# A change to a kernel

A Trainium2 kernel in raw Bass. Each change is traced through the code before it is run; then its result is given, and at the end why.

## The inputs

From the reference program:

~~~python
kernel_name = 'mk_gps_d2_gnn_r32_1842f0'
~~~

The reference program's inputs, by name, type and shape:

~~~text
x: float32 [625, 1024]
src: int32 [10625]
dst: int32 [10625]
edge_weight: float32 [10625]
L0_gnn_W: float32 [1024, 1024]
L0_mix_gamma1: float32 [1024]
L0_mix_beta1: float32 [1024]
L0_mix_wq: float32 [1024, 16, 64]
L0_mix_wk: float32 [1024, 16, 64]
L0_mix_wv: float32 [1024, 16, 64]
L0_mix_wo: float32 [16, 64, 1024]
L0_mix_w1: float32 [1024, 128]
L0_mix_b1: float32 [128]
L0_mix_w2: float32 [128, 1024]
L0_mix_b2: float32 [1024]
L0_ffn_gate_w: float32 [1024, 8]
L0_ffn_gate_up_w: float32 [8, 1024, 128]
L0_ffn_down_w: float32 [8, 64, 1024]
L1_gnn_rms_w: float32 [1024]
L1_gnn_W_down: float32 [1024, 256]
L1_gnn_Wl: float32 [256, 256]
L1_gnn_Wr: float32 [256, 256]
L1_gnn_att: float32 [4, 64]
L1_gnn_W_up: float32 [256, 1024]
L1_mix_Wq: float32 [1024, 1024]
L1_mix_Wk: float32 [1024, 1024]
L1_mix_Wv: float32 [1024, 1024]
L1_mix_Wo: float32 [1024, 1024]
L1_mix_bo: float32 [1024]
L1_mix_proj: float32 [266, 64]
L1_ffn_gate_w: float32 [16, 1024]
L1_ffn_We1: float32 [16, 511, 1024]
L1_ffn_be1: float32 [16, 511]
L1_ffn_We3: float32 [16, 511, 1024]
L1_ffn_be3: float32 [16, 511]
L1_ffn_We2: float32 [16, 1023, 512]
L1_ffn_be2: float32 [16, 1023]
L1_ffn_Ws1: float32 [1023, 1024]
L1_ffn_bs1: float32 [1023]
L1_ffn_Ws3: float32 [1023, 1024]
L1_ffn_bs3: float32 [1023]
L1_ffn_Ws2: float32 [1023, 1024]
L1_ffn_bs2: float32 [1023]
~~~

## The kernel

This version passes the check below. Parts that the changes do not touch are left out, as marked.

~~~python
from contextlib import ExitStack
import concourse.bass as bass
from concourse import mybir
F32 = mybir.dt.float32
BF16 = mybir.dt.bfloat16
F32R = mybir.dt.float32r
F16 = mybir.dt.float16
I32 = mybir.dt.int32
ACT = mybir.ActivationFunctionType
ALU = mybir.AluOpType
AX = mybir.AxisListType
P = 128
N = 625
T = 5
R = N // T
# ... lines 16 to 19 left out
EB = 85
EDGES = EB * R
M = 266
GH, GD = 4, 64
HID = GH * GD
# ... lines 25 to 28 left out
NBLK = (2 * N + NE1 * (BLK - 1)) // BLK
# ... lines 30 to 35 left out
        self.sem, self.n = sem, 0
    def mark(self, ins, by=1):
        ins.then_inc(self.sem, by)
        self.n += by
        return self.n
# ... lines 41 to 74 left out
    def issue(self, sp, until=None):
# ... lines 76 to 92 left out
def tok(t):
    return slice(t * R, (t + 1) * R)
def gps_kernel(nc, a, out):
    ctx = ExitStack()
    with ctx:
        def sem(name):
            return ctx.enter_context(nc.semaphore(name))
# ... lines 100 to 105 left out
        TABLE_ROWS = P * 3072
        tables_d = [dram(f"table{i}_d", (TABLE_ROWS, 2)) for i in range(2)]
        pairs_d = dram("pairs_d", (N, 2 * N))
        pid_d = dram("pid_d", (1, EDGES))
        xl_d = dram("xl_d", (N, HID))
        xr_d = dram("xr_d", (N, HID))
        score_d = dram("score_d", (TABLE_ROWS, GH))
        xn3_d = dram("xn3_d", (N, D))
        token_d = dram("token_d", (AHEAD * BLK, 2), I32)
        routed_d = dram("routed_d", (2 * N + AHEAD * BLK, D))
# ... lines 116 to 127 left out
        d_filled, d_emptied = sem("d_filled"), sem("d_emptied")
# ... lines 129 to 157 left out
        def after(eng, steps):
            eng.wait_ge(steps.sem, steps.n)
# ... lines 160 to 201 left out
        def pe_keep_busy(pe, n):
            sring.wait_empty(pe)
            for _ in range(n):
                pe.matmul(banks[7][:, 0:P], ones[:], ones[:], start=True, stop=True)
        def pe_transposes(pe, src, chunks=K):
            for k in range(chunks):
                ring = (dring, sring)[k % 2]
                bank = ring.produce(pe)
                for t in range(4):
                    ins = pe.transpose(bank[:, tok(t)], src[:, t, k * P:(k + 1) * P], ident[0:R, 0:R])
                ins.then_inc(ring.filled, 1)
            for g in range(chunks // 4):
                ring = (dring, sring)[g % 2]
                bank = ring.produce(pe)
                for j in range(4):
                    k = 4 * g + j
                    ins = pe.transpose(bank[:, tok(j)], src[:, 4, k * P:(k + 1) * P], ident[0:R, 0:R])
                ins.then_inc(ring.filled, 1)
        def evac_transposes(eng, ring, parity, dst, put, chunks=K, scaled=False):
# ... lines 221 to 223 left out
            for g in range(parity, chunks // 4, 2):
                bank = ring.consume(eng)
                if not scaled:
                    put(dst[:, 4 * g:4 * g + 4, 4 * R:N],
                        bank[:, 0:4 * R].rearrange("p (k r) -> p k r", k=4), 4 * g)\
                        .then_inc(ring.emptied, 1)
                else:
                    for j in range(4):
                        ins = put(dst[:, 4 * g + j, 4 * R:N], bank[:, tok(j)], 4 * g + j)
# ... lines 233 to 236 left out
        def pe_gemm_rows(pe, act_t, halves=2, chunks=K, beside=None):
            for h in range(halves):
                w = wt.take(pe)
                for t in range(T):
                    bank = dring.produce(pe)
                    for k in range(chunks):
                        ins = pe.matmul(bank[0:R, :], act_t[:, k, tok(t)], w[:, k * HALF:(k + 1) * HALF],
# ... lines 244 to 262 left out
        def pe_gemm_slot(pe, act_t, chunks):
            w = wt.take(pe)
            for h in range(2):
                for t in range(T):
                    bank = dring.produce(pe)
                    for k in range(chunks):
                        ins = pe.matmul(bank[0:R, :], act_t[:, k, tok(t)],
# ... lines 270 to 273 left out
        def rows_tiles(v, halves=2):
            for h in range(halves):
                for t in range(T):
                    yield t, slice(h * HALF, (h + 1) * HALF), dring.consume(v)[0:R, :]
        def cols_tiles(eng, halves=2, ring=dring):
            for m in range(4 * halves):
                for at, n in TOKEN_PIECES:
                    yield m, slice(at, at + n), ring.consume(eng)[:, 0:n]
        mid = scope()
        turned_a = sb("turned_a", [P, K, N], scope=mid)
        WIDE = 104
        flat_b = sb("flat_b", [P, T * HEADS * (DH + 1) + WIDE], scope=mid)
        flat_c = sb("flat_c", [P, T * D], scope=mid)
        flat_d = sb("flat_d", [P, T * HEADS * (DH + 1)], scope=mid)
        def as_turned(flat):
            return flat[:, 0:K * N].rearrange("p (k n) -> p k n", n=N)
# ... lines 290 to 294 left out
        CHUNKS, CHUNK = EB // CH_B, CH_B * R
# ... lines 296 to 310 left out
        pid = above(EB)
        pid_move = above(EB)
        edge_sums = above(2 * EB).rearrange("r (b k) -> r b k", k=2)
        edge_at = above(EB).bitcast(I32)
# ... lines 315 to 321 left out
        pairs = lower[0:R, 0:8 * N].rearrange("r (s k c) -> r s k c", s=2, k=2)
        adj_t = lower[0:R, 8 * N:13 * N].rearrange("r (s n) -> r s n", n=N)
# ... lines 324 to 334 left out
        ints, floats = flat_d[:, 0:4 * P].bitcast(I32), flat_d[:, 4 * P:8 * P]
# ... lines 336 to 343 left out
        with nc.Block() as block:
            @block.tensor
            def _(pe):
# ... lines 347 to 370 left out
                for t in range(T):
                    for p0, n in GROUPS:
                        bank = dring.produce(pe)
                        for p in range(p0, p0 + n):
                            ins = pe.matmul(bank[0:R, (p - p0) * PAIR:(p - p0 + 1) * PAIR], q_t[:, p, tok(t)],
# ... lines 376 to 380 left out
                def turn_adjacency(n):
# ... lines 382 to 386 left out
                    for s0, n in ((0, 4), (4, 1)):
                        bank = dring.produce(pe)
                        for j in range(n):
                            ins = pe.transpose(bank[0:R, tok(j)], weights[:, tok(s0 + j)], ident[0:R, 0:R])
                        ins.then_inc(d_filled, 1)
                    pe.wait_ge(d_filled, dring.made)
                    pe.sem_inc(adj_turned, 1)
                pe_gemm_rows(pe, ln1_t, beside=turn_adjacency)
            @block.gpsimd
            def _(pool):
# ... lines 397 to 401 left out
                pool.affine_select(out=ident[:], in_=ident[:], compare_op=ALU.not_equal, fill=1.0, base=0,
                                   pattern=[[-1, P]], channel_multiplier=1).then_inc(consts_made, 1)
                pool.affine_select(out=lower_tri, in_=lower_tri, compare_op=ALU.is_ge, fill=1.0, base=0,
                                   pattern=[[1, R]], channel_multiplier=-1).then_inc(spare_set, 1)
                pool.iota(spare_row.bitcast(I32), [[1, 1]], base=N * N, channel_multiplier=1).then_inc(spare_set, 1)
                pool.wait_ge(tables_clear, 32)
                for b in range(EB):
# ... lines 409 to 417 left out
                    pool.indirect_dma_start(
                        out=tables_d[b % 2], out_offset=bass.IndirectOffsetOnAxis(ap=edge_at[:, b:b + 1], axis=0),
                        in_=edge_sums[:, b, :], in_offset=None, compute_op=ALU.add).then_inc(added[b % 2], 16)
                def load_pairs(t):
                    for k in range(2):
                        pool.dma_start(pairs[:, t % 2, k, :],
                                       tables_d[k][0:N * N, :].rearrange("(d s) k -> d (s k)", s=N)[tok(t), :])\
                            .then_inc(pairs_in[t % 2], 16)
                pool.wait_ge(added[0], 16 * ((EB + 1) // 2))
                pool.wait_ge(added[1], 16 * (EB // 2))
# ... lines 428 to 430 left out
                for t in range(T):
# ... lines 432 to 435 left out
                    pool.dma_start(pairs_d[tok(t), :], pairs[:, t % 2, 0, :]).then_inc(pairs_out, 16)
# ... lines 437 to 440 left out
            def dve_ids(v):
# ... lines 442 to 447 left out
                ids_made.mark(v.tensor_copy(floats[0:EB, 0:2 * P].rearrange(halves, k=2)[:, :, 0:R],
                                            ints[0:EB, 0:2 * P].rearrange(halves, k=2)[:, :, 0:R]))
                step(v.tensor_copy(floats[0:R, 2 * P:].rearrange(halves, k=2)[:, :, 0:EB],
                                   ints[0:R, 2 * P:].rearrange(halves, k=2)[:, :, 0:EB]))
                v.tensor_copy(spare_f, spare_row[0:R, :].bitcast(I32)).then_inc(ids_made.sem, 1)
                ids_made.n += 1
                step(v.scalar_tensor_tensor(out=floats[0:EB, 0:R], in0=floats[0:EB, P:P + R], scalar=float(N),
                                            in1=floats[0:EB, 0:R], op0=ALU.mult, op1=ALU.add))
                step(v.scalar_tensor_tensor(out=pid, in0=floats[0:R, 3 * P:3 * P + EB], scalar=float(N),
                                            in1=floats[0:R, 2 * P:2 * P + EB], op0=ALU.mult, op1=ALU.add))
# ... lines 458 to 484 left out
            def _(v):
# ... lines 486 to 527 left out
                def keep_adjacency(n):
# ... lines 529 to 531 left out
                    v.tensor_copy(adj_t[:, 0:4, tok(t)], dring.consume(v)[0:R, 0:4 * R].rearrange("r (s n) -> r s n", n=R))\
                        .then_inc(d_emptied, 1)
                    v.tensor_copy(adj_t[:, 4, tok(t)], dring.consume(v)[0:R, 0:R]).then_inc(d_emptied, 1)
                dve_add_to_res(v, beside=keep_adjacency)
            @block.scalar
            def _(s):
# ... lines 538 to 545 left out
                s.dma_start(ints[0:EB, 0:R], a["src_rows"]).then_inc(ints_in, 16)
                s.dma_start(ints[0:EB, P:P + R], a["dst_rows"]).then_inc(ints_in, 16)
                s.dma_start(ints[0:R, 2 * P:2 * P + EB], a["src"]).then_inc(ints_in, 16)
                s.dma_start(ints[0:R, 3 * P:3 * P + EB], a["dst"]).then_inc(ints_in, 16)
                s.wait_ge(ids_made.sem, 4)
                s.dma_start(pid_d.rearrange("o (b e) -> (o b) e", e=R), floats[0:EB, 0:R]).then_inc(ids_out, 16)
# ... lines 552 to 564 left out
            def _(sp):
# ... lines 566 to 572 left out
                for table in tables_d:
                    sp.dma_start(table.rearrange("(p n c) k -> p n (c k)", p=P, c=HALF // 2),
# ... lines 575 to 579 left out
        mid_t = eq_buf[:, 0:N]
# ... lines 581 to 590 left out
        tile_order.insert(tile_order.index(("mlp", 2 * T - 1)), ("turn", 0))
        tile_order.append(("turn", 1))
        spare_at = [K * HID + 4 * HID]
# ... lines 594 to 612 left out
        no_edge_set, scores_clear = sem("no_edge_set"), sem("scores_clear")
        HALF_E = NE0 // 2
        gu_marks = {}
        def pe_logits(pe, act_t, gate, ne):
            bank = dring.produce(pe)
            for t in range(T):
                for k in range(K):
                    ins = pe.matmul(bank[0:R, t * GATE_W:(t + 1) * GATE_W], act_t[:, k, tok(t)],
                                    gate[:, k * ne:k * ne + GATE_W], start=(k == 0), stop=(k == K - 1))
            ins.then_inc(d_filled, 1)
        def dve_top2(v, r, ne, call):
# ... lines 624 to 632 left out
            v.sem_inc(router_sem[0], 1)
# ... lines 634 to 658 left out
        down_t = flat_b[:, 0:HID // P * N].rearrange("p (k n) -> p k n", n=N)
        xlr = flat_b[0:R, 2 * N:2 * N + T * 2 * HID].rearrange("r (t c) -> r t c", t=T)
        rms_scaled, xlr_made = sem("rms_scaled"), []
# ... lines 662 to 664 left out
        def pe_turn(pe, src, t, ready):
            pe.wait_ge(normed.sem, ready)
            for g, ring in ((0, dring), (1, sring)):
                bank = ring.produce(pe)
                for j in range(4):
                    ins = pe.transpose(bank[:, tok(j)], src[:, t, (4 * g + j) * P:(4 * g + j + 1) * P], ident[0:R, 0:R])
# ... lines 671 to 674 left out
            pe.wait_ge(s_emptied, mark[1])
        def keep_turned_rows(eng, ring, g, dst, t, copy):
            bank = ring.consume(eng)
            copy(dst[:, 4 * g:4 * g + 4, tok(t)], bank[:, 0:4 * R].rearrange("p (k r) -> p k r", k=4))\
                .then_inc(ring.emptied, 1)
        def dve_tile_var(v, t, eps):
            after(v, dve_step)
            dve_step.mark(v.bn_aggr(mv[:, t, :], stats[:, t, :, :].rearrange("p h s -> p (h s)")))
            after(v, dve_step)
            v.tensor_scalar(var_eps[:, t:t + 1], mv[:, t, 1:2], eps, None, ALU.add).then_inc(ln_var, 1)
            ln_calls[0] += 1
            return ln_calls[0]
        def dve_tile_norm(v, src, dst, t, call):
            v.wait_ge(ln_root, call)
            dve_step.mark(v.reciprocal(rstd[:, t:t + 1], root[:, t:t + 1]))
            after(v, dve_step)
            normed.mark(v.tensor_scalar(dst[:, t, :], src[:, t, :], mv[:, t, 0:1], rstd[:, t:t + 1],
                                        ALU.subtract, ALU.mult))
        def act_tile_root(s, t):
            act_calls[0] += 1
            s.wait_ge(ln_var, act_calls[0])
            s.activation(root[:, t:t + 1], var_eps[:, t:t + 1], ACT.Sqrt).then_inc(ln_root, 1)
# ... lines 697 to 702 stand in the diff
        gat_at = [0]
        def carve(floats, rows=R):
            gat_at[0] += floats
# ... lines 706 to 712 stand in the diff
        lrelu_flat = carve(GB * HID)
        lrelu = lrelu_flat.rearrange("r (b c) -> r b c", b=GB)
        src1_f, dst1_f = lrelu_flat[:, 0:EB], lrelu_flat[:, EB:2 * EB]
        xl_pad = carve(T * GH * P).rearrange("r (s h c) -> r s h c", s=T, h=GH)
        top = carve(T * GH).rearrange("r (t h) -> r t h", h=GH)
        gden = carve(T * GH).rearrange("r (t h) -> r t h", h=GH)
        sq = carve(2 * N, rows=P).rearrange("p (s n) -> p s n", s=2)
        MC = 89
        context = carve(2 * 3 * 2 * (DH + 1), rows=MC).rearrange("p (s c d) -> p s c d", s=2, c=3)
# ... lines 722 to 757 stand in the diff
            after(v, gat_step)
            gat_step.mark(v.tensor_tensor(lrelu, lrelu, att_b.unsqueeze(1).to_broadcast([R, GB, HID]), ALU.mult))
# ... lines 760 to 768 stand in the diff
        neg_q = carve(T * HEADS).rearrange("r (t h) -> r t h", h=HEADS)
        neg_k = carve(T * HEADS).rearrange("r (t h) -> r t h", h=HEADS)
        SEL = 100
        pair_sel = sb("pair_sel", [P, SEL + HEADS - 2], scope=mix)
        kmax = carve(T * HEADS).rearrange("r (t h) -> r t h", h=HEADS)
        assert gat_at[0] <= 3 * 4096
        hmax = sb("hmax", [R, HEADS], scope=mix)
        gmax = sb("gmax", [HEADS, 1], scope=mix)
        gdiag = sb("gdiag", [HEADS, HEADS], scope=mix)
        kf_flat = sb("kf", [R, 2 * M], scope=mix)
        kf = kf_flat[:].rearrange("r (s m) -> r s m", s=2)
        qf_flat = sb("qf", [R, 2 * 3 * MC], scope=mix)
        qf = qf_flat[:].rearrange("r (s m) -> r s m", s=2)
        qf_t = sb("qf_t", [MC, 2, 3, R], scope=mix)
        q_top = sb("q_top", [R, 2, 2], scope=mix)
        row_den = sb("row_den", [R, T], scope=mix)
        eps_ratio = sb("eps_ratio", [P, 1], scope=mix)
        o1 = x_buf[0:R, 0:T * D].rearrange("r (t d) -> r t d", d=D)
        bo = q1_t[0:R, 0:2, 0:HALF]
        scores = ends_flat[:, 0:2 * GH * N].rearrange("r (s n h) -> r s n h", s=2, h=GH)
        counts = [flat[:, 0:2 * N].rearrange("r (n k) -> r n k", k=2) for flat in (lrelu_flat, wring[0:R, 2, 2048:])]
        probs = x_buf[0:R, 0:2 * GH * N].rearrange("r (s h n) -> r s h n", s=2, h=GH)
        probs_t = v1_flat[:, 0:2 * T * GH * R].rearrange("r (s a h d) -> r s a h d", s=2, a=T, h=GH)
        scale_diag = [flat[:, 0:GH * R].rearrange("r (h d) -> r h d", h=GH) for flat in (kf_flat, qf_flat)]
        gat_t = q1_t[:, 6:8, :]
# ... lines 794 to 802 stand in the diff
        CH = ((0, MC), (MC, MC), (2 * MC, M - 2 * MC))
        RATIO, EPS_F = float(M) ** -0.5, 1e-4
        UNITS, Q_LAG = HEADS * T, T
        hs_names = ("k_prod", "k_exp", "k_feat", "k_used", "q_prod", "q_top_made", "q_exp", "q_turned",
                    "q_feat", "q_used", "ctx_copied", "o_copied")
        hsem = {n: sem(n) for n in hs_names}
        score_in = [sem("score_in_0"), sem("score_in_1")]
        count_in = [sem("count_in_0"), sem("count_in_1")]
        TURN_AT = {2: 0, 4: 1, 6: 2, 7: 3, 8: 4}
        ROWS_AT = {4: 0, 6: 1, 7: 2, 8: 3, 9: 4}
        FIND_AT = {2: 2, 4: 3, 6: 4}
        WEIGH_AT = {0: 0, 1: 1, 3: 2, 5: 3, 7: 4}
        tops_made, exps_made, diags_made = sem("tops_made"), sem("exps_made"), sem("diags_made")
        soft = Steps(sem("soft"))
        gat_marks = {}
        with nc.Block() as block:
            @block.tensor
            def _(pe):
                def agg_tile(n):
                    h, t = agg_order[n]
                    bank = dring.produce(pe)
                    for s in range(T):
                        ins = pe.matmul(bank[0:R, :], adj_t[:, s, tok(t)], support[:, s, h * HALF:(h + 1) * HALF],
# ... lines 826 to 841 left out
                for kind, n in tile_order:
# ... lines 843 to 852 left out
                    pe.matmul(bank[0:R, :], mid_t[:, tok(t)], w[:, D + h * HALF:D + (h + 1) * HALF],
# ... lines 854 to 856 left out
                def turn_hidden(t):
                    pe.wait_ge(hidden_done, t + 1)
                    bank = sring.produce(pe)
                    for c in range(4):
                        ins = pe.transpose(bank[:, tok(c)], rows[:, t, c * P:(c + 1) * P], ident[0:R, 0:R])
                    ins.then_inc(s_filled, 1)
                    turned["hidden", t] = sring.made
                for h in range(2):
                    w = wt.take(pe)
                    for t in range(T):
# ... lines 867 to 869 left out
                        for k in range(K):
                            ins = pe.matmul(bank[0:R, :], x_t[:, k, tok(t)], w[:, k * HALF:(k + 1) * HALF],
# ... lines 872 to 888 left out
                for h in range(2):
                    for t in range(T):
# ... lines 891 to 893 left out
                        for k in range(4):
                            ins = pe.matmul(bank[0:R, :], x_t[:, k, tok(t)],
# ... lines 896 to 906 left out
                for n, (at, cols) in enumerate(TOKEN_PIECES):
# ... lines 908 to 910 left out
                    for m in range(2):
                        bank = dring.produce(pe)
                        for k in range(K):
                            ins = pe.matmul(bank[:, 0:cols], w[:, k * HID + m * P:k * HID + (m + 1) * P],
# ... lines 915 to 917 left out
                def ends(h, m):
# ... lines 919 to 921 left out
                    for t in range(T):
                        bank = dring.produce(pe)
                        for side in range(2):
                            for k in range(2):
                                at = K * HID + side * 2 * HID + k * HID
                                ins = pe.matmul(bank[0:R, side * HID:(side + 1) * HID], down_t[:, k, tok(t)],
                                                w[:, at:at + HID], start=(k == 0), stop=(k == 1))
# ... lines 929 to 934 left out
                def key_products(n):
                    pe.wait_ge(s_emptied, keys_made)
                    for u in range(n * KMAX_U, (n + 1) * KMAX_U):
                        h, t, p0 = u // T, u % T, DH * (u // T % 2)
                        bank = dring.produce(pe)
                        pe.matmul(bank[0:R, 0:M], k1_t[p0:p0 + DH, h // 2, tok(t)], proj[p0:p0 + DH, :],
# ... lines 941 to 943 left out
                for side in range(2):
                    bank = dring.produce(pe)
                    for k in range(K):
                        pe.wait_ge(squared.sem, side * K + k + 1)
                        at = HEADS - 2 - 2 * k
                        for t in range(T):
                            ins = pe.matmul(bank[0:R, t * SEL:(t + 1) * SEL], sq[:, k % 2, tok(t)],
# ... lines 951 to 954 left out
                    pe.sem_inc(d_filled, 1)
# ... lines 956 to 963 left out
                for u in range(UNITS + Q_LAG + 3):
                    h, t, p0 = u // T, u % T, DH * (u // T % 2)
                    if u < UNITS:
                        if u >= 1:
                            pe.wait_ge(hsem["k_exp"], u)
                        pe.matmul(banks[0][0:R, 0:M], k1_t[p0:p0 + DH, h // 2, tok(t)], proj[p0:p0 + DH, :],
                                  start=True, stop=True).then_inc(hsem["k_prod"], 1)
                    q = u - Q_LAG
                    if 0 <= q < UNITS:
# ... lines 973 to 975 left out
                        pe.matmul(banks[1 + q % 2][0:R, 0:M], q1_t[p0:p0 + DH, h // 2, tok(t)], proj[p0:p0 + DH, :],
# ... lines 977 to 1018 left out
                def turn_probs(t):
                    pe.wait_ge(diags_made, t + 1)
                    for a in range(T):
                        bank = sring.produce(pe)
                        for h in range(GH):
                            ins = pe.matmul(bank[0:R, tok(h)], probs[:, t % 2, h, tok(a)], scale_diag[t % 2][:, h, :],
# ... lines 1025 to 1027 left out
                def gat_rows(t):
                    pe.wait_ge(s_emptied, gat_marks["turned", t])
                    if t == 0:
                        pe.wait_ge(xl_in, 16 * GH)
                    bank = sring.produce(pe)
                    for pair in range(2):
                        for h in (2 * pair, 2 * pair + 1):
                            for a in range(T):
                                ins = pe.matmul(bank[:, tok(pair)], xl_pad[:, a, h, :], probs_t[:, t % 2, a, h, :],
                                                start=(h % 2 == 0 and a == 0), stop=(h % 2 == 1 and a == T - 1))
                    ins.then_inc(s_filled, 1)
                def attend(n):
                    if n in TURN_AT:
                        turn_probs(TURN_AT[n])
                    if n in ROWS_AT:
                        gat_rows(ROWS_AT[n])
                pe_gemm_rows(pe, k1_t, beside=attend)
                sring.wait_empty(pe)
                pe_gemm_slot(pe, gat_t, 2)
            @block.gpsimd
            def _(pool):
                pool_rank(pool, router, NE0, rank_made)
                pool.memset(no_edge[:], NO_EDGE).then_inc(no_edge_set, 1)
# ... lines 1051 to 1057 stand in the diff
                pool.memset(v1_flat[:, T * HEADS * (DH + 1):], 0.0).then_inc(v1_set, 1)
                pool.memset(pair_sel[:], 0.0).then_inc(v1_set, 1)
                pool.wait_ge(v1_set, 3)
# ... lines 1061 to 1082 stand in the diff
                def add_agg(n):
                    h, t = agg_order[n]
                    half = slice(h * HALF, (h + 1) * HALF)
                    bank = dring.consume(v)[0:R, :]
                    v.wait_ge(x_added[t], 16)
                    dve_step.mark(v.tensor_tensor(res[:, t, half], bank, res[:, t, half], ALU.add))
                    after(v, dve_step)
                    v.sem_inc(d_emptied, 1)
                def copy(o, i):
                    return v.tensor_copy(o, i)
                for n in range(EARLY_AGG):
                    add_agg(n)
                v.wait_ge(bias_in, 32)
                evac_transposes(v, dring, 0, q_t, lambda o, i, k: v.tensor_scalar(
                    o, i, gb[:, 0, k:k + 1], gb[:, 1, k:k + 1], ALU.mult, ALU.add), scaled=True)
                def add_output(n):
                    half = slice(n // T * HALF, (n // T + 1) * HALF)
                    v.wait_ge(mlp_out.sem, n + 1)
                    dve_step.mark(v.tensor_tensor(res[:, n % T, half], res[:, n % T, half], kp[:, n % T, half], ALU.add))
                    after(v, dve_step)
                    dve_half_stats(v, res, n % T, n // T)
                calls = {}
                for kind, n in tile_order:
# ... lines 1106 to 1159 left out
                for k in range(K):
                    part = wring[:, 5, k * HID:(k + 1) * HID]
# ... lines 1162 to 1177 left out
                        keep_turned_rows(v, dring, 0, x1_t, T - 1, copy)
                    for m in range(2):
                        bank = dring.consume(v)
                        v.tensor_copy(down_t[:, m, at:at + cols], bank[:, 0:cols]).then_inc(d_emptied, 1)
                after(v, normed)
                dve_step.mark(v.tensor_tensor(var_eps[:], rstd[:], rstd[:], ALU.mult))
                after(v, dve_step)
                dve_step.mark(v.tensor_tensor(var_eps[:], var_eps[:], mv[:, :, 1], ALU.mult))
                after(v, dve_step)
                v.tensor_scalar(var_eps[:], var_eps[:], 1e-6, None, ALU.add).then_inc(ln_var, 1)
                ln_calls[0] += 1
                v.wait_ge(ln_root, ln_calls[0])
                dve_step.mark(v.reciprocal(rstd[:], root[:]))
                after(v, dve_step)
                for t in range(T):
                    v.tensor_scalar(xlr[:, t, :], dring.consume(v)[0:R, :], rstd[:, t:t + 1], None, ALU.mult)\
                        .then_inc(d_emptied, 1)
                xlr_made.append(dring.taken)
                v.wait_ge(gat_in, 48)
                gat_step.mark(v.tensor_copy(src1_f, src1_i))
                gat_step.mark(v.tensor_copy(dst1_f, dst1_i))
                after(v, gat_step)
                gat_step.mark(v.scalar_tensor_tensor(out=src1_f, in0=dst1_f, scalar=float(N), in1=src1_f,
# ... lines 1201 to 1207 stand in the diff
                            yield
                for _ in all_steps(range(QK_GROUPS)):
                    pass
                v.wait_ge(v1_set, 5)
                for n, (t, cols, bank) in enumerate(rows_tiles(v)):
                    h0 = cols.start // DH
                    v.tensor_copy(v1[:, t, h0:h0 + HALF // DH, 0:DH],
                                  bank.rearrange("r (h d) -> r h d", d=DH)).then_inc(d_emptied, 1)
                    for u in range(n * KMAX_U, (n + 1) * KMAX_U):
                        product = dring.consume(v)
                        v.tensor_reduce(kmax[:, u % T, u // T:u // T + 1], product[0:R, 0:M], AX.X, ALU.max)\
                            .then_inc(d_emptied, 1)
                    if n in V_GROUP_AT:
                        for _ in edge_logits(v, V_GROUP_AT[n]):
                            pass
                for neg in (neg_q, neg_k):
                    bank = dring.consume(v)[0:R, 0:T * SEL].rearrange("r (t h) -> r t h", h=SEL)[:, :, 0:HEADS]
                    v.tensor_copy(neg[:], bank).then_inc(d_emptied, 1)
                v.wait_ge(d_emptied, dring.taken)
                v.tensor_reduce(hmax[:], kmax[:].rearrange("r t h -> r h t"), AX.X, ALU.max).then_inc(hmax_made, 1)
                bank = dring.consume(v)
                dve_step.mark(v.tensor_reduce(gmax[:], bank[0:HEADS, 0:R], AX.X, ALU.max))
                after(v, dve_step)
                v.sem_inc(d_emptied, 1)
                v.tensor_scalar(gdiag[:], ident[0:HEADS, 0:HEADS], gmax[:, 0:1], None, ALU.mult).then_inc(gdiag_made, 1)
                bank = dring.consume(v)[0:R, 0:HEADS]
                v.tensor_tensor(neg_k[:], neg_k[:], bank.unsqueeze(1).to_broadcast([R, T, HEADS]),
                                ALU.subtract).then_inc(d_emptied, 1)
                v.wait_ge(d_emptied, dring.taken)
                v.sem_inc(negs_made, 1)
                def find_top(t, h):
                    if h == 0:
                        v.wait_ge(score_in[t % 2], 32 * (t // 2 + 1))
                    soft.mark(v.tensor_reduce(top[:, t, h:h + 1], scores[:, t % 2, :, h], AX.X, ALU.max))
                    if h == GH - 1:
                        after(v, soft)
                        v.tensor_scalar(top[:, t, :], top[:, t, :], -1.0, None, ALU.mult).then_inc(tops_made, 1)
# ... lines 1245 to 1251 stand in the diff
                    q = u - Q_LAG
                    if 0 <= q < UNITS:
                        h, t = q // T, q % T
                        v.wait_ge(hsem["q_prod"], q + 1)
                        dve_step.mark(v.tensor_reduce(q_top[:, q % 2, 0:1], banks[1 + q % 2][0:R, 0:M], AX.X, ALU.max))
                        after(v, dve_step)
                        v.tensor_tensor(q_top[:, q % 2, 1:2], neg_q[:, t, h:h + 1], q_top[:, q % 2, 0:1],
                                        ALU.subtract).then_inc(hsem["q_top_made"], 1)
                    q = u - Q_LAG - 3
                    if 0 <= q < UNITS and q % T == T - 1:
                        h = q // T
                        v.wait_ge(hsem["q_used"], q + 1)
                        rows_o = banks[6 + h % 2][0:R, 0:T * (DH + 1)].rearrange("r (t d) -> r t d", d=DH + 1)
                        dve_step.mark(v.reciprocal(row_den[:], rows_o[:, :, DH]))
                        after(v, dve_step)
                        v.tensor_tensor(o1[:, :, h * DH:(h + 1) * DH], rows_o[:, :, 0:DH],
                                        row_den[:].unsqueeze(2).to_broadcast([R, T, DH]), ALU.mult)\
                            .then_inc(hsem["o_copied"], 1)
                    k = u - 2
                    if 0 <= k < UNITS and k % T == T - 1:
                        h = k // T
                        v.wait_ge(hsem["k_used"], k + 1)
# ... lines 1274 to 1279 left out
                    if u in LATE_STEP_AT:
                        next(late, None)
                for _ in late:
                    pass
                v.wait_ge(hsem["o_copied"], HEADS)
                evac_transposes(v, dring, 0, k1_t, lambda o, i, k: v.tensor_copy(o, i))
                def weigh(t):
                    v.wait_ge(count_in[t % 2], 32 * (t // 2 + 1))
                    soft.mark(v.tensor_tensor(counts[t % 2][:, tok(t), 1], counts[t % 2][:, tok(t), 1],
# ... lines 1289 to 1321 left out
            def _(s):
# ... lines 1323 to 1349 left out
                def keep_hidden(t):
                    s.activation(x_t[:, 0:4, tok(t)], sring.consume(s)[:, 0:4 * R].rearrange("p (k r) -> p k r", k=4),
# ... lines 1352 to 1422 left out
                def keep_rows(t):
                    s.activation(gat_t[:, :, tok(t)], sring.consume(s)[:, 0:2 * R].rearrange("p (k r) -> p k r", k=2),
# ... lines 1425 to 1431 left out
                    if t:
                        keep_rows(t - 1)
                    if t + 2 < T:
                        exps(t + 2)
                keep_rows(T - 1)
            @block.sync
            def _(sp):
                sp.dma_start(b1_col[:], a["L0_b1"]).then_inc(bias_in, 16)
                sp.dma_start(bcast[:], a["L0_b2"].to_broadcast([R, D])).then_inc(bias_in, 16)
                sp.wait_ge(d_filled, mlp_tiles[-1])
                wt.issue(sp, until=GNN_LOAD + 3)
                sp.wait_ge(no_edge_set, 1)
                for part in range(2):
                    sp.dma_start(score_d.rearrange("(q p n c) h -> q p n (c h)", q=2, p=P, c=HALF // GH)[part],
                                 no_edge[:].unsqueeze(1).to_broadcast([P, 12, HALF])).then_inc(scores_clear, 16)
                wt.issue(sp, until=GNN_LOAD + 4)
                sp.wait_ge(*wt.freed[GATE_UP_LOAD])
                sp.dma_start(src1_i, a["src"]).then_inc(gat_in, 16)
                sp.dma_start(dst1_i, a["dst"]).then_inc(gat_in, 16)
                sp.dma_start(att_b, a["att"].to_broadcast([R, HID])).then_inc(gat_in, 16)
                sp.wait_ge(d_emptied, xlr_made[0])
                for r0, n in ((0, 112), (112, R - 112)):
# ... lines 1454 to 1459 stand in the diff
                    sp.dma_start(xl_pad[:, :, h, h % 2 * GD:(h % 2 + 1) * GD],
                                 xl_d.rearrange("(t p) d -> p t d", p=R)[:, :, h * GD:(h + 1) * GD]).then_inc(xl_in, 16)
                def load_split(to, rows, done):
                    for r0, n in ((0, 112), (112, R - 112)):
                        sp.dma_start(to[r0:r0 + n], rows[r0:r0 + n]).then_inc(done, 16)
                def load_scores(t):
                    load_split(scores[:, t % 2, :, :].rearrange("r n h -> r (n h)"),
# ... lines 1467 to 1473 stand in the diff
                sp.wait_ge(hsem["q_used"], UNITS)
                sp.dma_start(bo, a["L1_bo"].to_broadcast([R, D]).rearrange("r (a c) -> r a c", a=2)).then_inc(bias_in, 16)
                for t in range(2, T):
                    sp.wait_ge(exps_made, t - 1)
                    load_scores(t)
                    sp.wait_ge(diags_made, t - 1)
                    load_counts(t)
                wt.issue(sp, until=FFN_LOADS)
        mix.close()
        mid.close()
        ffn = scope()
        shared = sb("shared", [R, T, D], scope=ffn)
        w_pick = sb("w_pick", [R, 2, T], scope=ffn)
        slot_i = sb("slot_i", [R, 2, T], I32, scope=ffn)
        expert_i = sb("expert_i", [1, AHEAD], I32, scope=ffn)
        node_of = sb("node_of", [P, AHEAD, 2], I32, scope=ffn)
        pairs_i = sb("pairs_i", [1, 1], I32, scope=ffn)
        nodes_in, xn3_out = sem("nodes_in"), sem("xn3_out")
        s12 = scope()
        x3_t = sb("x3_t", [P, K, N], scope=s12)
        hid_t = sb("hid_t", [P, K, N], scope=s12)
        gate16 = sb("gate16", [P, (K - 1) * NE1 + GATE_W], scope=s12)
        bs13 = sb("bs13", [P, 2, K], scope=s12)
        bs2_b = sb("bs2_b", [R, D], scope=s12)
        hid_sq = sb("hid_sq", [P, N], scope=s12)
        sq_sum = sb("sq_sum", [P, N], scope=s12)
        r1 = Router(sb, s12, "r1", NE1)
        earlier = sb("earlier", [P, P], scope=s12)
        before = sb("before", [R, T + 1, NE1], scope=s12)
# ... lines 1503 to 1507 left out
        blk_i = sb("blk_i", [1, AHEAD], I32, scope=s12)
# ... lines 1509 to 1512 left out
        node_id = sb("node_id", [R, 2, T, 2], I32, scope=s12)
        no_node = sb("no_node", [P, AHEAD, 2], I32, scope=s12)
# ... lines 1515 to 1522 left out
        def load_expert(sp, expert, m, slot):
            sp.dma_start(wring[:, slot, :], expert_rows[bass.ds(expert * 3 + m, 1), :, :]
                         .rearrange("m p c -> (m p) c")).then_inc(wt.loaded[slot], 16)
        with nc.Block() as block:
            @block.tensor
            def _(pe):
# ... lines 1529 to 1564 left out
            def _(v):
# ... lines 1566 to 1578 left out
                v.sem_inc(hits_made, 1)
# ... lines 1580 to 1582 left out
                v.sem_inc(d_emptied, 1)
                step(v.tensor_scalar(blocks[:], count[:], 0.0, None, ALU.is_gt))
                for n in range(1, -(-N // BLK)):
# ... lines 1586 to 1614 left out
                v.sem_inc(slots_made, 1)
                for n, (m, cols, bank) in enumerate(cols_tiles(v)):
# ... lines 1617 to 1620 left out
                    v.sem_inc(units_made, 1)
# ... lines 1622 to 1626 left out
                v.sem_inc(time_clipped, 1)
# ... lines 1628 to 1630 left out
            def _(s):
# ... lines 1632 to 1634 left out
                for m in range(K):
                    for at, n in TOKEN_PIECES:
# ... lines 1637 to 1640 left out
                        s.sem_inc(half_made, 1)
# ... lines 1642 to 1645 left out
            def _(pool):
# ... lines 1647 to 1651 left out
                ffn_consts.mark(pool.affine_select(out=earlier[:], in_=earlier[:], compare_op=ALU.is_ge, fill=1.0,
                                                   base=0, pattern=[[-1, P]], channel_multiplier=1))
                for n in range(2):
                    for place in range(2):
                        ffn_consts.mark(pool.iota(node_id[:, n, :, place], [[R, T]], base=n * place * N,
                                                  channel_multiplier=1))
                ffn_consts.mark(pool.iota(no_node[:, :, 1], [[1, AHEAD]], base=2 * N, channel_multiplier=AHEAD))
                ffn_consts.mark(pool.iota(blk_i[:], [[1, AHEAD]], base=0, channel_multiplier=0))
# ... lines 1660 to 1665 left out
                for n in range(2):
                    for t in range(T):
                        pool.indirect_dma_start(
                            out=token_d, out_offset=bass.IndirectOffsetOnAxis(ap=slot_i[:, n, t:t + 1], axis=0),
                            in_=node_id[:, n, t, :], in_offset=None).then_inc(tokens_out, 16)
# ... lines 1671 to 1686 left out
            def _(sp):
# ... lines 1688 to 1709 left out
        index_of = sb("index_of", [P, 2], I32, scope=s13)
        place_of = sb("place_of", [P, 2], I32, scope=s13)
# ... lines 1712 to 1725 left out
        S, TIMES, WT, DOT, E, ROOT, INV, A, Y0, C, TMP, HALVES = (
            slice(0, 3), slice(3, 6), slice(6, 8), slice(8, 10), 10, 11, 12, 13, 14, slice(15, 17), slice(17, 20),
            slice(20, 23))
# ... lines 1729 to 1741 left out
        with nc.Block() as block:
# ... lines 1743 to 1751 left out
            def load_biases(s, j, parity):
                expert = s.value_load(expert_i[0:1, bass.ds(j, 1)], min_val=0, max_val=NE1 - 1)
                s.dma_start(b13[:, parity, :], bias_rows[bass.ds(expert, 1), :, :]
                            .rearrange("e p c -> (e p) c")).then_inc(biases_in[parity], 16)
                s.dma_start(b2_b[:, parity, :], a["expert_b2"][bass.ds(expert, 1), :].to_broadcast([P, D]))\
                    .then_inc(biases_in[parity], 16)
            @block.tensor
            def _(pe):
# ... lines 1760 to 1766 left out
                def routed(j, i, s, first):
# ... lines 1768 to 1784 left out
                    if not (first and s == 0):
# ... lines 1786 to 1813 left out
            def _(v):
# ... lines 1815 to 1818 left out
                def routed(j, i, s, first):
# ... lines 1820 to 1831 left out
                    if not (first and s == 0):
# ... lines 1833 to 1840 left out
                    if not first:
# ... lines 1842 to 1849 left out
                def root_of(dst, value, halves):
                    v.sem_inc(to_root.sem, 1)
# ... lines 1852 to 1893 left out
                v.sem_inc(scales_made, 1)
# ... lines 1895 to 1897 left out
                for t in range(T):
# ... lines 1899 to 1905 left out
                    v.sem_inc(second_added, 1)
# ... lines 1907 to 1922 left out
            def _(s):
# ... lines 1924 to 1935 left out
                def routed(j, i, p, first):
# ... lines 1937 to 1964 left out
            def _(pool):
                def gather(j, s, index):
                    pool.indirect_dma_start(out=picked[:, s, :], out_offset=None, in_=xn3_d,
                                            in_offset=bass.IndirectOffsetOnAxis(ap=index, axis=0))\
                        .then_inc(picked_in[s], 16)
                def routed(j, i, s, first):
# ... lines 1971 to 1973 left out
                    pool.tensor_copy(index_of[:, s:s + 1], node_of[:, bass.ds(j + 2, 1), 0]).then_inc(index_copied, 1)
                    if not first:
                        pool.wait_ge(stored[s], 16 * i)
                    pool.tensor_copy(place_of[:, s:s + 1], node_of[:, bass.ds(j, 1), 1]).then_inc(index_copied, 1)
                    pool.wait_ge(index_copied, 2 * j + 2)
                    pool.sem_inc(gather_ready, 1)
                    gather(j + 2, s, index_of[:, s:s + 1])
                    pool.wait_ge(o_made, 2 * j + 2)
                    pool.sem_inc(place_ready, 1)
                    pool.indirect_dma_start(out=routed_d,
                                            out_offset=bass.IndirectOffsetOnAxis(ap=place_of[:, s:s + 1], axis=0),
                                            in_=out_rows[:, s, :], in_offset=None).then_inc(stored[s], 16)
# ... lines 1986 to 1994 left out
            def _(sp):
                def routed(j, i, s, first):
                    if first:
                        return
                    expert = sp.value_load(expert_i[0:1, bass.ds(j, 1)], min_val=0, max_val=NE1 - 1)
# ... lines 2000 to 2004 left out
                for p in range(2):
                    sp.wait_ge(stored[p], pairs * 16)
                    sp.sem_inc(blocks_done, 1)
                sp.wait_ge(blocks_done, 2)
                by_token = routed_d[0:2 * N, :].rearrange("(n t p) d -> t p n d", n=2, t=T)
# ... lines 2010 to 2026 left out
def arrays_of(x, src, dst, edge_weight, **w):
# ... lines 2028 to 2033 left out
    r["src"] = np.asarray(src).reshape(R, EB)
    r["dst"] = np.asarray(dst).reshape(R, EB)
    r["src_rows"], r["dst_rows"] = r["src"].T, r["dst"].T
    r["edge_w"] = np.asarray(edge_weight).reshape(R, EB).T.reshape(1, EDGES)
# ... lines 2038 to 2050 left out
    r["att"] = w["L1_gnn_att"].reshape(1, HID)
# ... lines 2052 to 2071 left out
def kernel(**inputs):
# ... lines 2073 to 2078 left out
    result = nc.dram_tensor("result", (N, D), F32, kind="ExternalOutput").ap()
# ... lines 2080 to 2082 left out
~~~

## The check

Each version is built for the chip and then run in the instruction-level simulator with its race detector on. The run must end, and the outputs must be finite and agree with the reference within bounds. A version can fail by a data race, a semaphore race, a deadlock, NaN or inf, wrong values, a read of memory that it has not written, or a refusal by the build. The simulator fills memory that was never written with NaN and refuses most reads of bytes that still belong to an earlier tile. The race detector takes semaphore waits and drains, with what follows from them, as order. Queue order serves between TensorE's matmuls and transposes, except in the row-tile case below; on another engine it does not order a compute instruction's write after an earlier compute instruction's read, whatever the distance. It also counts as data races, when nothing orders them, two engines on one PSUM bank and 32-partition quadrant, reads included; two matmuls from different row tiles of one tiling mode into one bank and quadrant; and two Pool instructions in which different Q7 cores both read or both write the same 16 partitions, the cores being counted from each operand's start partition. A wait on an engine's compute instruction covers its earlier compute instructions. Most reads of SBUF or PSUM bytes last written under another tensor's name are refused, padding included.

## Change 1, to the kernel above

~~~diff
--- before.py
+++ after.py
@@ -697,6 +697,7 @@
         mix = scope()
         x_buf = flat_d
         EBL = EB + T
+        SCATTER_LAG = 13
         GB = 5
         GROUPS_E = EB // GB
         gat_buf = wring[:, 3:6, :].rearrange("p s c -> p (s c)")
@@ -706,7 +707,7 @@
             return gat_buf[0:rows, gat_at[0] - floats:gat_at[0]]
         logit = carve(EBL * GH).rearrange("r (b h) -> r b h", h=GH)
         att_b = carve(HID)
-        src1_i, dst1_i, cell_i = carve(EB).bitcast(I32), carve(EB).bitcast(I32), carve(EBL).bitcast(I32)
+        src1_i, dst1_i, cell_i = carve(EB).bitcast(I32), carve(EB).bitcast(I32), carve(EB).bitcast(I32)
         ends_flat = carve(4 * GB * HID)
         gl, gr = (ends_flat[:, k * 2 * GB * HID:(k + 1) * 2 * GB * HID].rearrange("r (s b c) -> r s b c", s=2, b=GB)
                   for k in range(2))
@@ -722,36 +723,28 @@
         gathered = [sem("gathered_0"), sem("gathered_1")]
         group_used, logits_made = sem("group_used"), sem("logits_made")
         gat_step, cells_made = Steps(sem("gat_step")), sem("cells_made")
+        loops_out = sem("loops_out")
         gat_in, scores_out, xl_zero, xl_in = sem("gat_in"), sem("scores_out"), sem("xl_zero"), sem("xl_in")
-        def gather_block(pool, g, j):
-            b = g * GB + j
+        def gather_block(pool, b):
+            g, j = b // GB, b % GB
             if g >= 2 and j == 0:
                 pool.wait_ge(group_used, g - 1)
             for table, index, to in ((xl_d, src1_i, gl), (xr_d, dst1_i, gr)):
-                if g < GROUPS_E:
-                    pool.indirect_dma_start(
-                        out=to[:, g % 2, j, :], out_offset=None, in_=table,
-                        in_offset=bass.IndirectOffsetOnAxis(ap=index[:, b:b + 1], axis=0))\
-                        .then_inc(gathered[g % 2], 16)
-                else:
-                    pool.dma_start(to[:, g % 2, j, :], table[tok(j), :]).then_inc(gathered[g % 2], 16)
-        def scatter_block(pool, g, j):
-            b = g * GB + j
-            if j == 0:
-                pool.wait_ge(logits_made, g + 1)
-            if b:
+                pool.indirect_dma_start(
+                    out=to[:, g % 2, j, :], out_offset=None, in_=table,
+                    in_offset=bass.IndirectOffsetOnAxis(ap=index[:, b:b + 1], axis=0))\
+                    .then_inc(gathered[g % 2], 16)
+        def scatter_block(pool, b):
+            if b % GB == 0:
+                pool.wait_ge(logits_made, b // GB + 2)
+            if b == 0:
+                pool.wait_ge(loops_out, 16)
+            else:
                 pool.wait_ge(scores_out, 16 * b)
             pool.indirect_dma_start(
                 out=score_d, out_offset=bass.IndirectOffsetOnAxis(ap=cell_i[:, b:b + 1], axis=0),
                 in_=logit[:, b, :], in_offset=None).then_inc(scores_out, 16)
-        def edge_logits(v, g):
-            v.wait_ge(gathered[g % 2], 2 * GB * 16 * (g // 2 + 1))
-            if g:
-                v.wait_ge(logits_made, g)
-            gat_step.mark(v.tensor_tensor(lrelu, gl[:, g % 2, :, :], gr[:, g % 2, :, :], ALU.add))
-            after(v, gat_step)
-            v.sem_inc(group_used, 1)
-            yield
+        def logits_of(v, first):
             gat_step.mark(v.scalar_tensor_tensor(out=lrelu, in0=lrelu, scalar=0.2, in1=lrelu,
                                                  op0=ALU.mult, op1=ALU.max))
             yield
@@ -760,9 +753,23 @@
             yield
             after(v, gat_step)
             v.tensor_reduce(
-                logit[:, g * GB:(g + 1) * GB, :].rearrange("r b h -> r (b h)"),
+                logit[:, first:first + GB, :].rearrange("r b h -> r (b h)"),
                 lrelu.rearrange("r b (h d) -> r (b h) d", d=GD), AX.X, ALU.add).then_inc(logits_made, 1)
             yield
+        def loop_logits(v):
+            gat_step.mark(v.tensor_tensor(lrelu, xlr[:, :, 0:HID], xlr[:, :, HID:], ALU.add))
+            after(v, gat_step)
+            for _ in logits_of(v, EB):
+                pass
+        def edge_logits(v, g):
+            v.wait_ge(gathered[g % 2], 2 * GB * 16 * (g // 2 + 1))
+            v.wait_ge(logits_made, g + 1)
+            gat_step.mark(v.tensor_tensor(lrelu, gl[:, g % 2, :, :], gr[:, g % 2, :, :], ALU.add))
+            after(v, gat_step)
+            v.sem_inc(group_used, 1)
+            yield
+            for _ in logits_of(v, g * GB):
+                yield
         q1_t, k1_t = turned_a, as_turned(flat_c)
         v1_flat = flat_b[0:R, :]
         v1 = v1_flat[:, 0:T * HEADS * (DH + 1)].rearrange("r (t h d) -> r t h d", t=T, h=HEADS)
@@ -794,9 +801,10 @@
         DN = float(DH) ** -0.25
         KMAX_U = HEADS * T // (2 * T)
         QK_GROUPS = 5
-        V_GROUP_AT = {1: 5, 4: 6, 6: 7, 9: 8}
+        V_GROUP_AT = {1: 5, 3: 6, 6: 7, 8: 8}
         LATE_GROUP = QK_GROUPS + len(V_GROUP_AT)
-        LATE_STEP_AT = {6 + 21 * g // 2 + 2 * n for g in range(GROUPS_E + 1 - LATE_GROUP) for n in range(4)}
+        LATE_STEP_AT = {1 + n for n in range(4)} | {
+            8 + 47 * g // 5 + n for g in range(GROUPS_E - LATE_GROUP - 1) for n in (0, 1, 3, 4)}
         v1_set, hmax_made, gdiag_made = sem("v1_set"), sem("hmax_made"), sem("gdiag_made")
         squared, squares_used = Steps(sem("squared")), sem("squares_used")
         negs_made, ratio_set, features_set = sem("negs_made"), sem("ratio_set"), sem("features_set")
@@ -1051,7 +1059,7 @@
                 for t in range(T):
                     pool.wait_ge(normed.sem, LN_MLP + t + 1)
                     pool.dma_start(res[:, t, :], a["x"][tok(t), :], accum_op=ALU.add).then_inc(x_added[t], 16)
-                pool.wait_ge(scores_clear, 32)
+                pool.wait_ge(logits_made, 1)
                 pool.wait_ge(scratch_out, 64)
                 pool.memset(eps_ratio[:], EPS_F * RATIO).then_inc(ratio_set, 1)
                 pool.memset(v1[:, :, :, DH:DH + 1], 1.0).then_inc(v1_set, 1)
@@ -1061,22 +1069,16 @@
                 pool.memset(pair_sel[0:DH, HEADS - 2:HEADS - 1], -0.5).then_inc(v1_set, 1)
                 pool.memset(pair_sel[DH:P, HEADS - 1:HEADS], -0.5).then_inc(v1_set, 1)
                 pool.wait_ge(v1_set, 5)
-                for t in range(T):
-                    pool.iota(cell_i[:, EB + t:EB + t + 1], [[1, 1]], base=t * R * (N + 1), channel_multiplier=N + 1)\
-                        .then_inc(cells_made, 1)
                 pool.wait_ge(gat_in, 48)
-                for g in range(2):
-                    for j in range(GB):
-                        gather_block(pool, g, j)
-                pool.wait_ge(cells_made, T + 1)
+                for b in range(2 * GB):
+                    gather_block(pool, b)
+                pool.wait_ge(cells_made, 1)
                 pool.memset(xl_pad, 0.0).then_inc(xl_zero, 1)
-                pool.wait_ge(scores_clear, 32)
-                for g in range(GROUPS_E + 2):
-                    for j in range(GB):
-                        if g + 2 <= GROUPS_E:
-                            gather_block(pool, g + 2, j)
-                        if g:
-                            scatter_block(pool, g - 1, j)
+                for b in range(2 * GB, EB + SCATTER_LAG):
+                    if b < EB:
+                        gather_block(pool, b)
+                    if b >= SCATTER_LAG:
+                        scatter_block(pool, b - SCATTER_LAG)
             @block.vector
             def _(v):
                 dve_layer_norm(v, res, kp, 1e-6, halves_done=True)
@@ -1201,7 +1203,9 @@
                                                      op0=ALU.mult, op1=ALU.add))
                 after(v, gat_step)
                 v.tensor_copy(cell_i[:, 0:EB], src1_f).then_inc(cells_made, 1)
-                v.wait_ge(cells_made, T + 1)
+                v.wait_ge(cells_made, 1)
+                v.wait_ge(d_emptied, xlr_made[0])
+                loop_logits(v)
                 def all_steps(groups):
                     for g in groups:
                         for _ in edge_logits(v, g):
@@ -1245,7 +1249,7 @@
                 def find_tops(t):
                     for h in range(GH):
                         find_top(t, h)
-                late = all_steps(range(LATE_GROUP, GROUPS_E + 1))
+                late = all_steps(range(LATE_GROUP, GROUPS_E))
                 v.memset(qf[:, :, M:3 * MC], 0.0).then_inc(features_set, 1)
                 v.memset(context[:, :, :, DH + 1:], 0.0).then_inc(features_set, 1)
                 for u in range(UNITS + Q_LAG + 4):
@@ -1454,6 +1458,10 @@
                     for table, at in ((xl_d, 0), (xr_d, HID)):
                         sp.dma_start(table.rearrange("(t p) d -> p t d", p=R)[r0:r0 + n],
                                      xlr[r0:r0 + n, :, at:at + HID]).then_inc(scratch_out, 16)
+                sp.wait_ge(scores_clear, 32)
+                sp.wait_ge(logits_made, 1)
+                sp.dma_start(score_d[0:N * (N + 1), :].rearrange("(t p m) h -> p t m h", t=T, m=N + 1)[:, :, 0, :],
+                             logit[:, EB:, :]).then_inc(loops_out, 16)
                 wt.issue(sp, until=24)
                 sp.wait_ge(xl_zero, 1)
                 for h in range(GH):
@@ -1467,7 +1475,7 @@
                                score_d[0:N * N, :].rearrange("(d n) h -> d (n h)", n=N)[tok(t), :], score_in[t % 2])
                 def load_counts(t):
                     load_split(counts[t % 2].rearrange("r n k -> r (n k)"), pairs_d[tok(t), :], count_in[t % 2])
-                sp.wait_ge(scores_out, 16 * EBL)
+                sp.wait_ge(scores_out, 16 * EB)
                 for t in range(2):
                     load_scores(t)
                     load_counts(t)
~~~

### Trace

1. The diff, in order.
 - `SCATTER_LAG = 13` is added.
 - `cell_i` shrinks from 90 to 85 columns, so later carves move down 5 floats.
 - `loops_out` is a new semaphore. `gather_block` and `scatter_block` take a flat block number. The plain-DMA branch for self-loops goes.
 - `edge_logits` is split. `logits_of` writes `logit[:, first:first+GB]`, and `loop_logits` reads `xlr` and writes `logit[:, 85:90]`.
 - `V_GROUP_AT`, `LATE_STEP_AT` and `late` change.
 - Pool's first `scores_clear` wait becomes `logits_made` 1. The iotas and the second `scores_clear` wait go, and the two loops change.
 - The vector engine waits on `cells_made` 1 and on `d_emptied`, then runs `loop_logits`.
 - Sync gains a DMA from `logit` into the diagonal of `score_d`, and its final wait becomes `16 * EB`.

2. Carves: `logit` 360, `att_b` 256, then 3 × 85 = 255, so `ends_flat` begins at float 871. All uses are 4-byte elements, so an odd float offset is aligned. `scores` needs 2·4·625 = 5000 of its 5120 floats. The total shrinks, so `assert gat_at[0] <= 3 * 4096` still holds.

3. Operands of `loop_logits`: `xlr[:, :, 0:HID]` is [125, 5, 256], as is `xlr[:, :, HID:]`, and `lrelu` is [125, 5, 256] because T = GB = 5. The inputs are SBUF tensors starting at partition 0. The output `logit[:, 85:90, :]` flattens to [125, 20], matching the reduce over 64.

4. Is `xlr` complete when read? Its five `tensor_scalar` writes increment `d_emptied`, and `xlr_made.append(dring.taken)` records the total. `v.wait_ge(d_emptied, xlr_made[0])` stands before the read. The list is filled earlier in the same Python function, so index 0 exists.

5. `src1_f` and `dst1_f` live in `lrelu_flat`. Could the first add overwrite them while `cell_i` is being copied? The copy increments `cells_made`, and the vector engine waits on 1 before `loop_logits`. The earlier `src1_i` conversions are covered by `after(v, gat_step)`. `att_b` is covered by `gat_in` 48.

6. `xlr` occupies `flat_b` floats 1250 to 3810, and `v1` occupies 0 to 5200. Pool's `memset(v1[..., DH:DH+1], 1.0)` falls on `xlr`, which now has a second reader. Pool waits for `logits_made` 1 (the loop reduce, which follows the add) and `scratch_out` 64 (the stores). Both readers are finished. The later vector copies into `v1` follow on the same engine past `edge_logits` waits at `logits_made` 1 and above.

7. Counting `logits_made`: the loop gives 1 and group g gives g + 2.
 - `edge_logits(g)` waits for g + 1: 1 for g = 0, 9 for g = 8, 17 for g = 16. Each means the previous reduce has read `lrelu`.
 - `scatter_block` at b = 0 waits 2, at b = 40 waits 10, at b = 80 waits 18. Each is exactly its own group.

8. Buffers: the gather of group g ≥ 2 waits `group_used` g − 1, which the add of group g − 2 posts. For g = 2 that is 1, for g = 16 it is 15. Each group posts 10 × 16 = 160 on `gathered[g % 2]`, and the wait is 160·(g//2 + 1). The next group of that parity cannot be issued before the vector engine passed the wait, so no foreign increment can fill the count.

9. Pool loop for deadlock: b runs 10 to 97.
 - At b = 10, gather 10 waits `group_used` 1, and groups 0 and 1 are already issued.
 - At b = 13, scatter 0 needs group 0 logits.
 - At b = 48, scatter 35 needs group 7, whose last gather was block 39.
 - At b = 93, scatter 80 needs group 16, whose gathers ended at b = 84. The last is scatter 84 at b = 97.
 No scatter needs a gather placed behind it.

10. `loops_out` chain: sync waits for `scores_clear` 32, whose DMAs it issued itself, and for `logits_made` 1, which needs only `gat_in`, `xlr` and the cell copy. The `gat_in` loads and `scratch_out` stores stand before it on sync. Nothing in that chain needs the later `wt.issue(sp, until=24)` as printed: the `xlr` products precede it. Pool reaches scatter 0 after `loops_out` 16. No cycle forms.

11. Diagonal addresses: N(N+1) = 391250 rows, within `TABLE_ROWS` = 393216. The view with m = 626 picks (125t + p)·626 = d·625 + d. Shapes are [125, 5, 4] on both sides, and the SBUF partition is dim 0. The layout matches `xlr[p, t]`, node 125t + p. The removed iota gave base t·R·(N+1) with multiplier N+1, the same cells.

12. Ordering in `score_d`: does the removal of both Pool waits expose scatters to the clear? Clear → sync's wait → diagonal DMA → `loops_out` 16 → scatter 0 → `scores_out` 16·b chain. The DMA notes in the Trainium skill (DMA: Bandwidth & Descriptors) say that only the full completion count shows that data landed, and each link waits for one. If an edge is itself a self-edge, it writes the same logit formula, so order is harmless. The final load waits 16·85, which is all scatters and, through scatter 0, the diagonal.

13. The clear DMA also reads `no_edge`. Pool's memsets, gathers and `xl_pad` memset no longer wait on `scores_clear` itself. Would they overwrite `no_edge`? The allocation of `no_edge` is in left-out lines. An alias with `eps_ratio`, `pair_sel`, `v1` or the `wring` carves cannot be shown from printed code. No fault can be claimed here, though it stays the open risk.

14. Pool's `cell_i` reads come after `cells_made` 1, and the single increment is the vector copy. The `xl_pad` bytes are a separate carve, and sync still waits on `xl_zero`. `xl_d` is complete at `scratch_out` 64.

15. Schedule: `V_GROUP_AT` supplies 5, 6, 7, 8 at n = 1, 3, 6, 8, so `LATE_GROUP` = 9. Late groups 9 to 16 give 8 × 4 = 32 yields. `LATE_STEP_AT` has 4 + 7 × 4 = 32 entries with starts 8, 17, 26, 36, 45, 55, 64 and last 68, below 89. A remainder would be drained by `for _ in late`. Suspended steps leave only `lrelu` in flight, and `counts[0]` is loaded over it only after all `scores_out`.

16. Weighing: values, counts, shapes and the waits for the moved reads all close. The riskiest new access is the `xlr` read beside Pool's `v1` memset, closed by `pool.wait_ge(logits_made, 1)`. The unseen place of `no_edge` is the residual doubt, as a data race. The forecast is that the version passes.

Verdict before the run: it passes the check (chance of passing: 80 in 100).

### Result

The version passed the check. It also gave the right result on a Trainium2 chip.

## Why change 1 passed

A near version failed with a data race:

~~~text
RaceCondition: Single-core race (core 0)
WRITE(flat_b) without proper synchronization with prior op READ(flat_b) which is DVE instruction #540, but this WRITE is only synchronized with DVE instructions through #535.
Prior Instruction I-6544 : DVE TensorTensor wait:S[d_emptied]>=169 out=[dt.float32@wring_set+18279:[[24576, 125], [1, 1280]]] in=[dt.float32@flat_b_set+1250:[[5304, 125], [512, 5], [1, 256]], dt.float32@flat_b_set+1506:[[5304, 125], [512, 5], [1, 256]]] op=AluOpType.add  update:S[gat_step]++1
Current Instruction I-5229 :  PL Memset out=[dt.float32@flat_b_set+64:[[5304, 125], [65, 80]]] mode=Const constant=1065353216  update:S[v1_set]++1
~~~

From that version to this one:

~~~diff
--- before.py
+++ after.py
@@ -724,4 +724,5 @@
         group_used, logits_made = sem("group_used"), sem("logits_made")
         gat_step, cells_made = Steps(sem("gat_step")), sem("cells_made")
+        loops_out = sem("loops_out")
         gat_in, scores_out, xl_zero, xl_in = sem("gat_in"), sem("scores_out"), sem("xl_zero"), sem("xl_in")
         def gather_block(pool, b):
@@ -737,5 +738,8 @@
             if b % GB == 0:
                 pool.wait_ge(logits_made, b // GB + 2)
-            pool.wait_ge(scores_out, 16 * (b + 1))
+            if b == 0:
+                pool.wait_ge(loops_out, 16)
+            else:
+                pool.wait_ge(scores_out, 16 * b)
             pool.indirect_dma_start(
                 out=score_d, out_offset=bass.IndirectOffsetOnAxis(ap=cell_i[:, b:b + 1], axis=0),
@@ -1056,4 +1060,5 @@
                     pool.wait_ge(normed.sem, LN_MLP + t + 1)
                     pool.dma_start(res[:, t, :], a["x"][tok(t), :], accum_op=ALU.add).then_inc(x_added[t], 16)
+                pool.wait_ge(logits_made, 1)
                 pool.wait_ge(scratch_out, 64)
                 pool.memset(eps_ratio[:], EPS_F * RATIO).then_inc(ratio_set, 1)
@@ -1457,5 +1462,5 @@
                 sp.wait_ge(logits_made, 1)
                 sp.dma_start(score_d[0:N * (N + 1), :].rearrange("(t p m) h -> p t m h", t=T, m=N + 1)[:, :, 0, :],
-                             logit[:, EB:, :]).then_inc(scores_out, 16)
+                             logit[:, EB:, :]).then_inc(loops_out, 16)
                 wt.issue(sp, until=24)
                 sp.wait_ge(xl_zero, 1)
@@ -1471,5 +1476,5 @@
                 def load_counts(t):
                     load_split(counts[t % 2].rearrange("r n k -> r (n k)"), pairs_d[tok(t), :], count_in[t % 2])
-                sp.wait_ge(scores_out, 16 * (EB + 1))
+                sp.wait_ge(scores_out, 16 * EB)
                 for t in range(2):
                     load_scores(t)
~~~

The weakest place is `flat_b`. `xlr` occupies floats 1250 to 3810 of it, and Pool's `pool.memset(v1[:, :, :, DH:DH + 1], 1.0)` writes 80 single floats, 65 apart from float 64, straight through that range. Before the change the last readers of `xlr` were the sync stores, so `pool.wait_ge(scratch_out, 64)` was enough. `loop_logits` adds a vector read of the same bytes, which the `scratch_out` count does not cover.

The line that holds it is `pool.wait_ge(logits_made, 1)`. Its first increment comes from the reduce in `logits_of(v, EB)`, issued behind `after(v, gat_step)` on the add that reads `xlr`.

The near version had `scratch_out` but not that wait. Its message names this pair: the DVE TensorTensor reading `flat_b_set+1250` and `+1506`, and the Pool Memset at `flat_b_set+64` with step 65 and count 80, ordered with DVE only through #535 while the read is #540. The rule, that queues of two engines need synchronization between a read and a later overwrite, is in the message and in the skill's account of unsynchronised engines.

The other differing lines give the diagonal store its own semaphore, `loops_out`. The message says nothing of them, and no run isolates their effect.

The trace in hindsight. The forecast was right. Step 6 decided it: it saw that `xlr` gained a second reader under Pool's memset and closed it with `logits_made` 1, and step 16 named the same access as the riskiest. Recounts agree: 5·16·65 = 5200 floats of `v1`, `xlr` ending at 1250 + 2560 = 3810, 32 late yields against 4 + 28 slots, the last at 68, and 625·626 = 391250 rows within 393216.

Step 13 left open whether `no_edge` could be overwritten while the clear still reads it, since its allocation is in left-out lines. The simulator's race detector reported nothing there in this version, which settles that doubt for the check; the chip gave right values in its run, which does not by itself prove the order.

To carry over. When a change adds a compute read of a buffer that another engine later reuses, check that the reuser waits on that new reader too, and not only on the DMA stores that were its last readers before.
